# A change to a kernel

A Trainium2 kernel in Tile for eight cores. Each change is traced through the code before it is run; then its result is given, and at the end why.

## The inputs

From the reference program:

~~~python
kernel_name = 'mk_xattn_seq_d2_seqx_r8_cdd753'
~~~

The reference program's inputs, by name, type and shape, before any split over the cores:

~~~text
x: bfloat16 [8, 128, 256]
ctx_2048: bfloat16 [8, 128, 256]
L0_xattn_ln1_w: bfloat16 [256]
L0_xattn_ln1_b: bfloat16 [256]
L0_xattn_ln2_w: bfloat16 [256]
L0_xattn_ln2_b: bfloat16 [256]
L0_xattn_maa_x: bfloat16 [256]
L0_xattn_maa_w1: bfloat16 [256, 160]
L0_xattn_maa_w2: bfloat16 [5, 32, 256]
L0_xattn_maa_stack: bfloat16 [5, 256]
L0_xattn_time_decay: bfloat16 [256]
L0_xattn_decay_w1: bfloat16 [256, 64]
L0_xattn_decay_w2: bfloat16 [64, 256]
L0_xattn_faaaa: bfloat16 [32, 8]
L0_xattn_Wr: bfloat16 [256, 256]
L0_xattn_Wk: bfloat16 [256, 256]
L0_xattn_Wv: bfloat16 [256, 256]
L0_xattn_Wg: bfloat16 [256, 256]
L0_xattn_Wo: bfloat16 [256, 256]
L0_xattn_gn_w: bfloat16 [256]
L0_xattn_gn_b: bfloat16 [256]
L0_xattn_ffn_maa_k: bfloat16 [256]
L0_xattn_ffn_maa_r: bfloat16 [256]
L0_xattn_ffn_Wk: bfloat16 [256, 256]
L0_xattn_ffn_Wr: bfloat16 [256, 256]
L0_xattn_ffn_Wv: bfloat16 [256, 256]
L1_xattn_Wqkv0: bfloat16 [3072, 128]
L1_xattn_Wqkv1: bfloat16 [3072, 128]
L1_xattn_Winj0: bfloat16 [3072, 128]
L1_xattn_Winj1: bfloat16 [3072, 128]
L1_xattn_Wo: bfloat16 [128, 1024]
L1_xattn_bo: bfloat16 [128]
L1_xattn_r_w_bias: bfloat16 [16, 64]
~~~

## The kernel

This version passes the check below. Lines that stand in the diff are not repeated here, as marked.

~~~python
from concourse import mybir
import concourse.bass as bass
from concourse.masks import make_identity
AF = mybir.ActivationFunctionType
ALU = mybir.AluOpType
AX = mybir.AxisListType
BF = mybir.dt.bfloat16
FH = mybir.dt.float16
F32 = mybir.dt.float32
ET = mybir.EngineType
def input_shard_spec():
    c = ("core_a", "core_b", "hbm")
    return {"x": (c, None, None), "ctx_2048": (c, None, None)}
def kernel(tc, ins, outs):
    with tc.sbuf_pool(name="sb", bufs=1) as sb, tc.psum_pool(name="ps", bufs=1) as ps:
        with tc.manual_schedule(engines={ET.PE, ET.Activation, ET.DVE, ET.Pool, ET.SP}):
            _body(tc, ins, outs, sb, ps)
def _body(tc, ins, outs, sb, ps):
    nc = tc.nc
    ins = {k: v[tuple(slice(None) for _ in v.shape)] for k, v in ins.items()}
    P0 = "L0_xattn_"
    P1 = "L1_xattn_"
# ... lines 23 to 29 stand in the diff
    def mms(lst, start=True, stop=True):
        n = len(lst)
        for i, (o, l, r) in enumerate(lst):
            mm(o, l, r, start and i == 0, stop and i == n - 1)
    def v2(ap):
        return ap.rearrange("p (a t) -> p a t", a=2)
    xin = ins["x"][0]
    ctx = ins["ctx_2048"][0]
    def load_vec(eng, name, src, n):
        t = T([128, n], BF, name)
        with nc.allow_non_contiguous_dma(reason="small vector"):
            eng.dma_start(out=t[:], in_=src.rearrange("(a p) -> p a", p=128))
        return t
    def load_T(name, src):
        r, c = src.shape
# ... lines 45 to 51 stand in the diff
    SP.dma_start(out=x[:], in_=xin)
    mw1 = T([128, 2, 160], BF, "mw1")
# ... lines 54 to 80 stand in the diff
    WvT = load_T("WvT", ins[P0 + "Wv"])
# ... lines 82 to 87 stand in the diff
    tdec = load_vec(G, "tdec", ins[P0 + "time_decay"], 2)
    s0 = T([128, 2, 8], BF, "s0")
# ... lines 90 to 166 stand in the diff
    mms([(pw[:, 0:128], dw1[:, e, :], cur[e]) for e in range(2)], stop=False)
    def feat(pf, WT, src, start, stop):
        mms([(pf[:, o * 128:(o + 1) * 128], WT[:, e, o * 128:(o + 1) * 128], src[e]) for o in range(2) for e in range(2)], start, stop)
    xm = {}
    def pm_mm(f, b):
        pm = bank(b, f"pm{f}")
        l = []
        for e in range(2):
            o = pm[:, e * 128:(e + 1) * 128]
            if f < 4:
                l.append((o, w2A[:, f, e * 128:(e + 1) * 128], xA[:]))
            l.append((o, w2B[:, f, e * 128:(e + 1) * 128], xB[:]))
        mms(l)
        return pm
    def xm_tt(f, pm):
# ... lines 182 to 217 stand in the diff
        mms([(pv[:, d * 128:(d + 1) * 128], sel[:, dh * 4 + d, :], vT[:, Ti, :]) for d in range(4)])
        return pv
    pv0 = vexp(0, 0)
    pm3 = pm_mm(3, 2)
    prT = bank(7, "prT")
    feat(prT, WrT, cur, True, False)
    pv1 = vexp(1, 3)
    V.tensor_tensor(ae[0][:, 0:4, 1:128], pv0[:].rearrange("p (d t) -> p d t", d=4)[:, :, 0:127],
                    kT[:, 0:1, 0:127].to_broadcast([128, 4, 127]), ALU.mult)
    xm_tt(3, pm3)
    ve = {}
    def ve_copy(c, pv):
        ve[c] = T([128, 4, 128], BF, f"ve{c}")
        A.copy(ve[c][:], pv[:].rearrange("p (d t) -> p d t", d=4))
    def ae_tt(eng, c):
        Ti, dh = c // 2, c % 2
# ... lines 234 to 247 stand in the diff
    def scan(c):
        Ti, dh = c // 2, c % 2
        S[c] = T([128, 4, 128], BF, f"S{c}")
        V.tensor_tensor_scan(S[c][:].rearrange("p a b -> p (a b)"), wext[Ti][:].rearrange("p a b -> p (a b)"),
                             ae[Ti][:, dh * 4:dh * 4 + 4, :].rearrange("p a b -> p (a b)"), 0.0, ALU.mult, ALU.add)
# ... lines 253 to 336 stand in the diff
    rwf = T([128, 8], F32, "rwf")
# ... lines 338 to 392 stand in the diff
        l = []
        for w in range(2):
# ... lines 395 to 416 stand in the diff
    def qk_z(p):
        l = []
        for w in range(2):
# ... lines 420 to 436 stand in the diff
            for par in range(2):
                r0 = par * 64
                mm(s1b[p][par][:, it * 256:(it + 1) * 256], qT[p][r0:r0 + 64, it * 128:(it + 1) * 128], kT1[p][r0:r0 + 64, :], it == 0, it == 1)
    def maxes(p):
# ... lines 441 to 454 stand in the diff
                mm(s2b[p][par][:, jt * 256:(jt + 1) * 256], kT1[p][r0:r0 + 64, jt * 128:(jt + 1) * 128], qT[p][r0:r0 + 64, :], jt == 0)
        for par in range(2):
            r0 = par * 64
            mm(v2(s2b[p][par][:]), hot[r0:r0 + 64, :],
               mT[p][r0:r0 + 64].rearrange("p a b -> p (a b)")[:, None, :].to_broadcast([64, 2, 256]), stop=True)
    def exps(p):
        for par in range(2):
# ... lines 462 to 468 stand in the diff
            for it in range(2):
                o = (it * 2 + par) * 65
                for jt in range(2):
                    mm(po[p][:, o:o + 65], Pt[h][:, jt, it * 128:(it + 1) * 128], v1[:, jt, h, :], n == 0, n == 7)
                    n += 1
    def norm(p):
        ov = po[p][:, 0:260].rearrange("p (g d) -> p g d", d=65)
# ... lines 476 to 535 stand in the diff
            V.tensor_scalar(yh[:, it, :], py[:, it * 128:(it + 1) * 128], mv3[:, it, 0:1], rs3[:, it:it + 1], ALU.subtract, ALU.mult)
            PE.transpose(pyt[:, it, :], yh[:, it, :], idh[:])
        V.tensor_copy(mine[:].rearrange("p (a b) -> p a b", a=2), pyt[:])
        cc.remote_dma_broadcast_einops(every[:], mine[:], remote_sem=recv, repeat="R p f -> S p R f")
        cc.wait_inc(recv, 16, acquire=[every[:]])
    SP.dma_start(out=outs[0][:].rearrange("b p l -> p b l"), in_=every[:])
~~~

## The check

Each version is built for the chip and then run in the instruction-level simulator with its race detector on. The run must end, and the outputs must be finite and agree with the reference within bounds. A version can fail by a data race, a semaphore race, a deadlock, NaN or inf, wrong values, a read of memory that it has not written, or a refusal by the build. The simulator fills memory that was never written with NaN and refuses most reads of bytes that still belong to an earlier tile. Tile gives a tile its slot at its first write; tiles of one tag take their slots in the order in which the code first writes them, while other ready work may be reordered; a deadlock over slots is found when the kernel is built.

## Change 1, to the kernel above

~~~diff
--- before.py
+++ after.py
@@ -23,7 +23,8 @@
     V, A, G, PE, SP = nc.vector, nc.scalar, nc.gpsimd, nc.tensor, nc.sync
     def T(shape, dt, name):
         return sb.tile(shape, dt, name=name)
-    def bank(i, name, shape=(128, 512), dt=F32):
+    def bank(i, name, shape=None, dt=F32):
+        shape = shape or (128, 512)
         return ps.tile(list(shape), dt, name=name, tag=f"b{i}")
     def mm(o, l, r, start=False, stop=False):
         PE.matmul(o, l, r, start=start, stop=stop, skip_group_check=True)
@@ -45,7 +46,12 @@
         t = T([128, c // 128, r], BF, name)
         SP.dma_start_transpose(t[:], src)
         return t
-    A.preload_act_table(AF.Sqrt)
+    dmy = T([128, 512], BF, "dmy")
+    V.memset(dmy[:], 0.0)
+    def fill(t, n, cols=512):
+        for _ in range(n):
+            mm(t[:, 0:cols], dmy[:, 0:128], dmy[:, 0:cols], True, True)
+    A.preload_act_table(AF.Abs_reciprocal_sqrt)
     idf = T([128, 128], F32, "idf")
     make_identity(nc, idf[:])
     x = T([128, 256], BF, "x")
@@ -54,27 +60,37 @@
     A.dma_start(out=mw1[:], in_=ins[P0 + "maa_w1"].rearrange("(a p) c -> p a c", p=128))
     ln1w = load_vec(SP, "ln1w", ins[P0 + "ln1_w"], 2)
     ln1b = load_vec(A, "ln1b", ins[P0 + "ln1_b"], 2)
-    mx_x = load_vec(A, "mx_x", ins[P0 + "maa_x"], 2)
+    mx_x = load_vec(G, "mx_x", ins[P0 + "maa_x"], 2)
+    prev1 = load_vec(G, "prev1", ctx[1], 2)
     w2f = T([128, 256], BF, "w2f")
-    A.dma_start(out=w2f[:], in_=ins[P0 + "maa_w2"][0:4].flatten_outer_dims())
-    prev1 = load_vec(G, "prev1", ctx[1], 2)
+    G.dma_start(out=w2f[:], in_=ins[P0 + "maa_w2"][0:4].flatten_outer_dims())
     eps = T([128, 1], F32, "eps")
     V.memset(eps[:], 1e-5)
+    xB = T([128, 128], FH, "xB")
+    V.memset(xB[:], 0.0)
+    V.memset(xB[32:33, :], 1.0)
+    hsel = T([128, 16], BF, "hsel")
+    with nc.allow_low_precision(reason="exact 0/1"):
+        V.tensor_reduce(hsel[:], idf[:].rearrange("p (h d) -> p h d", d=8), AX.X, ALU.add)
+    blk = T([128, 128], BF, "blk")
+    V.tensor_copy(blk[:].rearrange("p (h d) -> p h d", d=8), hsel[:, :, None].to_broadcast([128, 16, 8]))
+    idb = T([128, 128], BF, "idb")
+    V.tensor_copy(idb[:], idf[:])
+    idh = T([128, 128], FH, "idh")
+    V.tensor_copy(idh[:], idf[:])
     w2B = T([128, 5, 256], BF, "w2B")
     V.memset(w2B[:], 0.0)
-    A.dma_start(out=w2B[0:32, 4, :], in_=ins[P0 + "maa_w2"][4])
-    A.dma_start(out=w2B[32:33, :, :], in_=ins[P0 + "maa_stack"].rearrange("(o f) e -> o f e", o=1))
+    msk = T([128, 4], F32, "msk")
+    V.tensor_reduce(msk[:], idf[:].rearrange("p (f c) -> p f c", f=4), AX.X, ALU.add)
+    R = T([128, 1032], BF, "R")
+    A.activation(R[:, 0:1024].rearrange("p (d m) -> p d m", d=8), blk[:, None, :].to_broadcast([128, 8, 128]), AF.Copy, scale=-0.125)
+    sel = T([128, 8, 128], BF, "sel")
+    A.activation(sel[:].rearrange("p d (h k) -> p d h k", k=8),
+                 idb[:].rearrange("p (h d) -> p d h", d=8)[:, :, :, None].to_broadcast([128, 8, 16, 8]), AF.Copy)
     dw1 = T([128, 2, 128], BF, "dw1")
     V.memset(dw1[:, :, 64:128], 0.0)
     dw2 = T([128, 256], BF, "dw2")
     V.memset(dw2[64:128, :], 0.0)
-    xB = T([128, 128], FH, "xB")
-    V.memset(xB[:], 0.0)
-    V.memset(xB[32:33, :], 1.0)
-    mB = T([128, 2, 256], FH, "mB")
-    mA = T([128, 2, 256], FH, "mA")
-    V.memset(mA[:, :, 160:256], 0.0)
-    V.memset(mB[:, :, 160:256], 0.0)
     wext = [T([128, 4, 128], F32, f"wext{i}") for i in range(2)]
     for i in range(2):
         V.memset(wext[i][:, :, 0:1], 0.0)
@@ -82,6 +98,8 @@
     WkT = load_T("WkT", ins[P0 + "Wk"])
     WrT = load_T("WrT", ins[P0 + "Wr"])
     WgT = load_T("WgT", ins[P0 + "Wg"])
+    G.dma_start(out=w2B[0:32, 4, :], in_=ins[P0 + "maa_w2"][4])
+    G.dma_start(out=w2B[32:33, :, :], in_=ins[P0 + "maa_stack"].rearrange("(o f) e -> o f e", o=1))
     with nc.allow_non_contiguous_dma(reason="small rows"):
         G.dma_start(out=dw1[:, :, 0:64], in_=ins[P0 + "decay_w1"].rearrange("(a p) c -> p a c", p=128))
     G.dma_start(out=dw2[0:64, :], in_=ins[P0 + "decay_w2"])
@@ -90,77 +108,61 @@
     with nc.allow_non_contiguous_dma(reason="state"):
         G.dma_start(out=s0[:], in_=ctx[2:10, :].flatten().rearrange("(T p d) -> p T d", p=128, d=8))
     uvec = load_vec(G, "uvec", ins[P0 + "faaaa"].flatten(), 2)
-    gnw = T([128, 256], BF, "gnw")
-    G.dma_start(out=gnw[:], in_=ins[P0 + "gn_w"].rearrange("(o f) -> o f", o=1).to_broadcast([128, 256]))
-    gnb = T([128, 256], BF, "gnb")
-    G.dma_start(out=gnb[:], in_=ins[P0 + "gn_b"].rearrange("(o f) -> o f", o=1).to_broadcast([128, 256]))
+    gnw = load_vec(G, "gnw", ins[P0 + "gn_w"], 2)
+    gnb = load_vec(G, "gnb", ins[P0 + "gn_b"], 2)
     WoT = load_T("WoT", ins[P0 + "Wo"])
     FkT = load_T("FkT", ins[P0 + "ffn_Wk"])
+    fmk = load_vec(SP, "fmk", ins[P0 + "ffn_maa_k"], 2)
     FrT = load_T("FrT", ins[P0 + "ffn_Wr"])
+    fmr = load_vec(SP, "fmr", ins[P0 + "ffn_maa_r"], 2)
+    u = T([128, 256], BF, "u")
+    SP.dma_start(out=u[:], in_=ctx)
     FvT = load_T("FvT", ins[P0 + "ffn_Wv"])
-    fmk = load_vec(SP, "fmk", ins[P0 + "ffn_maa_k"], 2)
-    fmr = load_vec(SP, "fmr", ins[P0 + "ffn_maa_r"], 2)
     ln2w = load_vec(SP, "ln2w", ins[P0 + "ln2_w"], 2)
     ln2b = load_vec(SP, "ln2b", ins[P0 + "ln2_b"], 2)
     prev0 = load_vec(SP, "prev0", ctx[0], 2)
-    u = T([128, 256], BF, "u")
-    SP.dma_start(out=u[:], in_=ctx)
     rwb = load_vec(SP, "rwb", ins[P1 + "r_w_bias"].flatten(), 8)
     bo = load_vec(SP, "bo", ins[P1 + "bo"], 1)
     Wi = [load_T(f"Wi{c}", ins[P1 + f"Winj{c}"]) for c in range(2)]
     Wq = [load_T(f"Wq{c}", ins[P1 + f"Wqkv{c}"]) for c in range(2)]
     W1oT = load_T("W1oT", ins[P1 + "Wo"])
-    idb = T([128, 128], BF, "idb")
-    V.tensor_copy(idb[:], idf[:])
-    idh = T([128, 128], FH, "idh")
-    V.tensor_copy(idh[:], idf[:])
-    msk = T([128, 4], F32, "msk")
-    V.tensor_reduce(msk[:], idf[:].rearrange("p (f c) -> p f c", f=4), AX.X, ALU.add)
-    hsel = T([128, 16], BF, "hsel")
-    with nc.allow_low_precision(reason="exact 0/1"):
-        V.tensor_reduce(hsel[:], idf[:].rearrange("p (h d) -> p h d", d=8), AX.X, ALU.add)
-    blk = T([128, 128], BF, "blk")
-    V.tensor_copy(blk[:].rearrange("p (h d) -> p h d", d=8), hsel[:, :, None].to_broadcast([128, 16, 8]))
+    pt = bank(0, "pt")
+    fill(pt, 7)
     st = T([128, 6], F32, "st")
     mv = T([128, 2], F32, "mv")
-    sd = T([128, 1], F32, "sd")
     rs = T([128, 1], F32, "rs")
+    V.tensor_scalar(R[:].rearrange("p (d r) -> p d r", r=129)[:, :, 0:128].rearrange("p d (h e) -> p d h e", e=8)[:, :, :, 0],
+                    hsel[:, None, :].to_broadcast([128, 8, 16]), 0.875, None, ALU.mult)
     V.bn_stats(st[:], x[:])
     V.bn_aggr(mv[:], st[:])
-    A.activation(sd[:], mv[:, 1:2], AF.Sqrt, bias=eps[:])
-    A.preload_act_table(AF.Exp)
-    lnw = T([128, 2], F32, "lnw")
-    V.tensor_copy(lnw[:], ln1w[:])
-    mxf = T([128, 2, 2], F32, "mxf")
-    V.tensor_copy(mxf[:, 0, :], mx_x[:])
-    V.tensor_scalar(mxf[:, 1, :], mx_x[:], -1.0, 1.0, ALU.mult, ALU.add)
-    V.reciprocal(rs[:], sd[:])
+    A.activation(rs[:], mv[:, 1:2], AF.Abs_reciprocal_sqrt, bias=eps[:])
+    bc = T([128, 128], BF, "bc")
+    V.scalar_tensor_tensor(bc[:], blk[:], -0.125, idb[:], ALU.mult, ALU.add)
     xh = T([128, 256], FH, "xh")
     V.tensor_scalar(xh[:], x[:], mv[:, 0:1], rs[:], ALU.subtract, ALU.mult)
+    mxf = T([128, 2], F32, "mxf")
+    V.tensor_copy(mxf[:], mx_x[:])
     xe = T([128, 2, 130], FH, "xe")
     V.tensor_copy(xe[:, :, 1], prev1[:])
-    w2A = T([128, 4, 256], BF, "w2A")
+    mB = T([128, 2, 160], FH, "mB")
     for e in range(2):
-        A.activation(mB[:, e, 0:160], mw1[:, e, :], AF.Copy, scale=mxf[:, 0, e:e + 1])
-    pt = bank(0, "pt")
+        A.activation(mB[:, e, :], mw1[:, e, :], AF.Copy, scale=mxf[:, e:e + 1])
+    A.preload_act_table(AF.Exp)
     mms([(pt[:, e * 128:(e + 1) * 128], xh[:, e * 128:(e + 1) * 128], idh[:]) for e in range(2)])
-    V.tensor_scalar(xe[:, 1, 2:130], pt[:, 128:256], ln1w[:, 1:2], ln1b[:, 1:2], ALU.mult, ALU.add)
-    A.activation(xe[:, 0, 2:130], pt[:, 0:128], AF.Identity, bias=ln1b[:, 0:1], scale=lnw[:, 0:1])
-    V.tensor_tensor(mA[:, :, 0:160], mw1[:], mB[:, :, 0:160], ALU.subtract)
+    for e in range(2):
+        V.tensor_scalar(xe[:, e, 2:130], pt[:, e * 128:(e + 1) * 128], ln1w[:, e:e + 1], ln1b[:, e:e + 1], ALU.mult, ALU.add)
     cur = [xe[:, e, 2:130] for e in range(2)]
-    prv = [xe[:, e, 1:129] for e in range(2)]
     sx = T([128, 2, 128], FH, "sx")
     V.tensor_tensor(sx[:], xe[:, :, 1:129], xe[:, :, 2:130], ALU.subtract)
     pl = bank(1, "pl")
-    l = []
-    for o in range(2):
-        for e in range(2):
-            l.append((pl[:, o * 128:(o + 1) * 128], mA[:, e, o * 128:(o + 1) * 128], cur[e]))
-            l.append((pl[:, o * 128:(o + 1) * 128], mB[:, e, o * 128:(o + 1) * 128], prv[e]))
-    mms(l)
+    fill(pl, 2, 256)
+    ln = [(pl[0:(128, 32)[o], o * 128:(o + 1) * 128], w_[:, e, o * 128:min(160, o * 128 + 128)], s_[e])
+          for w_, s_ in ((mw1, cur), (mB, [sx[:, 0, :], sx[:, 1, :]])) for o in range(2) for e in range(2)]
+    mms(ln)
     xA = T([128, 128], FH, "xA")
     A.activation(xA[:], pl[:, 0:128], AF.Tanh)
     A.activation(xB[0:32, :], pl[0:32, 128:256], AF.Tanh)
+    w2A = T([128, 4, 256], BF, "w2A")
     for f in (1, 2, 0, 3):
         V.tensor_scalar(w2A[:, f, :], w2f[:], msk[:, f:f + 1], None, ALU.mult)
     pw = bank(0, "pw")
@@ -182,36 +184,33 @@
         t = T([128, 2, 128], FH, f"xm{f}")
         V.tensor_tensor(t[:], v2(pm[:, 0:256]), sx[:], ALU.mult)
         xm[f] = [t[:, e, :] for e in range(2)]
+    pvT = bank(5, "pvT")
+    feat(pvT, WvT, cur, True, False)
     pm1 = pm_mm(1, 2)
     pm2 = pm_mm(2, 3)
-    pvT = bank(5, "pvT")
-    feat(pvT, WvT, cur, True, False)
+    pm0 = pm_mm(0, 4)
     xm_tt(1, pm1)
     xm_tt(2, pm2)
+    xm_tt(0, pm0)
+    ae = [T([128, 8, 128], BF, f"ae{i}") for i in range(2)]
+    for i in range(2):
+        V.tensor_copy(ae[i][:, :, 0], s0[:, i, :])
     mms([(pw[:, 0:128], dw1[:, e, :], xm[1][e]) for e in range(2)], start=False)
     dwT = T([128, 128], FH, "dwT")
     A.activation(dwT[:], pw[:, 0:128], AF.Tanh)
-    pm0 = pm_mm(0, 4)
     feat(pvT, WvT, xm[2], False, True)
     vT = T([128, 2, 128], FH, "vT")
     A.copy(vT[:], v2(pvT[:, 0:256]))
-    xm_tt(0, pm0)
     pw2 = bank(1, "pw2")
     mms([(pw2[:, i * 128:(i + 1) * 128], dw2[:, i * 128:(i + 1) * 128], dwT[:]) for i in range(2)])
     e1 = T([128, 2, 128], F32, "e1")
     A.activation(e1[:, 0, :], pw2[:, 0:128], AF.Exp, bias=tdec[:, 0:1])
-    sel = T([128, 8, 128], BF, "sel")
-    V.tensor_copy(sel[:].rearrange("p d (h k) -> p d h k", k=8),
-                  idb[:].rearrange("p (h d) -> p d h", d=8)[:, :, :, None].to_broadcast([128, 8, 16, 8]))
     pkT = bank(6, "pkT")
     feat(pkT, WkT, cur, True, False)
     feat(pkT, WkT, xm[0], False, True)
     A.activation(wext[0][:, :, 1:128], e1[:, 0:1, 0:127].to_broadcast([128, 4, 127]), AF.Exp, scale=-1.0)
     kT = T([128, 2, 128], FH, "kT")
     V.tensor_copy(kT[:], v2(pkT[:, 0:256]))
-    ae = [T([128, 8, 128], BF, f"ae{i}") for i in range(2)]
-    for i in range(2):
-        V.tensor_copy(ae[i][:, :, 0], s0[:, i, :])
     def vexp(c, b):
         Ti, dh = c // 2, c % 2
         pv = bank(b, f"pv{c}")
@@ -234,14 +233,14 @@
         eng.tensor_tensor(ae[Ti][:, dh * 4:dh * 4 + 4, 1:128], ve[c][:, :, 0:127],
                           kT[:, Ti:Ti + 1, 0:127].to_broadcast([128, 4, 127]), ALU.mult)
     ve_copy(1, pv1)
+    pm4 = pm_mm(4, 4)
     feat(prT, WrT, xm[3], False, True)
-    pm4 = pm_mm(4, 4)
+    pv2 = vexp(2, 5)
+    pv3 = vexp(3, 0)
     rT = T([128, 2, 128], BF, "rT")
     A.copy(rT[:], v2(prT[:, 0:256]))
-    pv2 = vexp(2, 5)
-    pv3 = vexp(3, 0)
+    ve_copy(2, pv2)
     A.activation(e1[:, 1, :], pw2[:, 128:256], AF.Exp, bias=tdec[:, 1:2])
-    ve_copy(2, pv2)
     A.activation(wext[1][:, :, 1:128], e1[:, 1:2, 0:127].to_broadcast([128, 4, 127]), AF.Exp, scale=-1.0)
     S = {}
     pr = {}
@@ -253,84 +252,93 @@
     def prod(c):
         pr[c] = T([128, 4, 128], BF, f"pr{c}")
         V.tensor_tensor(pr[c][:], S[c][:], rT[:, c // 2:c // 2 + 1, :].to_broadcast([128, 4, 128]), ALU.mult)
-    R = T([128, 1032], BF, "R")
-    patt = bank(6, "patt")
+    patt = [bank(6 + i, f"patt{i}") for i in range(2)]
     def red(c):
         Ti, dh = c // 2, c % 2
         for d in range(4):
             o = (dh * 4 + d) * 128
-            mm(patt[:, Ti * 128:(Ti + 1) * 128], pr[c][:, d, :], R[:, o:o + 128], start=(c == 0 and d == 0))
+            mm(patt[Ti][:, 0:128], pr[c][:, d, :], R[:, o:o + 128], start=False, stop=(dh == 1 and d == 3))
+    blkU = T([128, 2, 128], BF, "blkU")
+    for i in range(2):
+        G.tensor_scalar(blkU[:, i, :], blk[:], uvec[:, i:i + 1], None, ALU.mult)
+    lnw2 = T([128, 2], F32, "lnw2")
+    mxs = []
+    for p in range(8):
+        m = T([128, 2, 128], BF, f"mx{p}")
+        G.memset(m[:], 0.0)
+        mxs.append(m)
+    v1 = T([128, 2, 16, 65], FH, "v1")
+    G.memset(v1[:, :, :, 64:65], 1.0)
+    hot = T([128, 128], BF, "hot")
+    G.memset(hot[:], 0.0)
+    G.memset(hot[0:1, :], 1.0)
+    G.memset(hot[64:65, :], 1.0)
+    gnf = T([128, 2, 2], F32, "gnf")
+    G.tensor_scalar(gnf[:, 0, :], gnw[:], 0.5, None, ALU.mult)
+    G.tensor_scalar(gnf[:, 1, :], gnb[:], 0.5, None, ALU.mult)
     scan(0)
     ae_tt(V, 1)
     xm_tt(4, pm4)
-    V.tensor_scalar(R[:, 0:1024].rearrange("p (d m) -> p d m", d=8), blk[:, None, :].to_broadcast([128, 8, 128]), -0.125, None, ALU.mult)
-    V.tensor_scalar(R[:].rearrange("p (d r) -> p d r", r=129)[:, :, 0:128].rearrange("p d (h e) -> p d h e", e=8)[:, :, :, 0],
-                    hsel[:, None, :].to_broadcast([128, 8, 16]), 0.875, None, ALU.mult)
-    prod(0)
-    scan(1)
     pg = bank(2, "pg")
-    mms([(pg[:, 0:256], cur[e], WgT[:, e, :]) for e in range(2)] + [(pg[:, 0:256], xm[4][e], WgT[:, e, :]) for e in range(2)])
+    feat(pg, WgT, cur, True, False)
+    feat(pg, WgT, xm[4], False, True)
     ve_copy(3, pv3)
-    th = T([128, 256], F32, "th")
-    A.activation(th[:], pg[:, 0:256], AF.Tanh, scale=0.5)
-    yg = T([128, 256], F32, "yg")
-    A.copy(yg[:], pg[:, 0:256])
-    A.preload_act_table(AF.Sqrt)
-    red(0)
-    blkU = T([128, 2, 128], BF, "blkU")
-    for i in range(2):
-        G.tensor_scalar(blkU[:, i, :], blk[:], uvec[:, i:i + 1], None, ALU.mult)
-    bc = T([128, 128], BF, "bc")
-    V.scalar_tensor_tensor(bc[:], blk[:], -0.125, idb[:], ALU.mult, ALU.add)
     ae_tt(G, 2)
     rk = T([128, 2, 128], BF, "rk")
     G.tensor_tensor(rk[:], rT[:], kT[:], ALU.mult)
     ae_tt(G, 3)
-    pc = bank(7, "pc")
+    th = T([128, 256], F32, "th")
+    A.activation(th[:], pg[:, 0:256], AF.Tanh, scale=0.5)
+    A.preload_act_table(AF.Abs_reciprocal_sqrt)
+    prod(0)
+    scan(1)
+    pc = bank(3, "pc")
     mms([(pc[:, i * 128:(i + 1) * 128], blkU[:, i, :], rk[:, i, :]) for i in range(2)])
-    prod(1)
-    scan(2)
-    red(1)
     cx = T([128, 2, 128], FH, "cx")
     A.copy(cx[:], v2(pc[:, 0:256]))
     cv = T([128, 2, 128], BF, "cv")
     G.tensor_tensor(cv[:], cx[:], vT[:], ALU.mult)
-    g2 = T([128, 256], F32, "g2")
-    V.scalar_tensor_tensor(g2[:], th[:], 1.0, yg[:], ALU.add, ALU.mult)
+    pn = [bank((0, 5)[i], f"pn{i}") for i in range(2)]
+    g2T = T([128, 2, 128], FH, "g2T")
+    V.scalar_tensor_tensor(g2T[:].rearrange("p a b -> p (a b)"), th[:], 1.0, pg[:, 0:256], ALU.add, ALU.mult)
+    prod(1)
+    scan(2)
+    for i in range(2):
+        mm(patt[i][:, 0:128], cv[:, i, :], bc[:], start=True)
+    red(0)
+    red(1)
+    WoW = [T([128, 2, 256], FH, f"WoW{i}") for i in range(2)]
+    for i in range(2):
+        for e in range(2):
+            A.activation(WoW[i][:, e, :], WoT[:, e, :], AF.Copy, scale=gnf[:, i, e:e + 1])
+    px1 = bank(1, "px1")
+    mms([(px1[:, 0:256], idb[:], x[:])] + [(px1[:, 0:256], g2T[:, e, :], WoW[1][:, e, :]) for e in range(2)], stop=False)
     prod(2)
     scan(3)
+    sq = T([128, 2, 128], F32, "sq")
+    vs = T([128, 2, 16], F32, "vs")
+    rg = T([128, 2, 16], F32, "rg")
+    nrm = T([128, 2, 128], FH, "nrm")
+    agT = T([128, 2, 128], FH, "agT")
+    def gn_a(i):
+        A.activation(sq[:, i, :], patt[i][:, 0:128], AF.Square)
+        V.tensor_reduce(vs[:, i, :], sq[:, i, :].rearrange("p (h d) -> p h d", d=8), AX.X, ALU.add)
+        A.activation(rg[:, i, :], vs[:, i, :], AF.Abs_reciprocal_sqrt, bias=eps[:], scale=0.125)
+    def gn_b(i):
+        V.tensor_tensor(nrm[:, i, :].rearrange("p (h d) -> p h d", d=8), patt[i][:, 0:128].rearrange("p (h d) -> p h d", d=8),
+                        rg[:, i, :, None].to_broadcast([128, 16, 8]), ALU.mult)
+        mm(pn[i][:, 0:128], nrm[:, i, :], idh[:], True, True)
+    def gn_c(i):
+        V.tensor_tensor(agT[:, i, :], pn[i][:, 0:128], g2T[:, i, :], ALU.mult)
+        mm(px1[:, 0:256], agT[:, i, :], WoW[0][:, i, :], stop=(i == 1))
+    fill(pn[0], 3)
     red(2)
-    for i in range(2):
-        mm(patt[:, i * 128:(i + 1) * 128], cv[:, i, :], bc[:])
-    gw = T([128, 256], F32, "gw")
-    V.scalar_tensor_tensor(gw[:], g2[:], 0.5, gnw[:], ALU.mult, ALU.mult)
-    gb = T([128, 256], FH, "gb")
     prod(3)
-    red(3)
-    V.scalar_tensor_tensor(gb[:], g2[:], 0.5, gnb[:], ALU.mult, ALU.mult)
-    px1 = bank(1, "px1")
-    mm(px1[:, 0:256], idb[:], x[:], start=True)
-    pagt = bank(0, "pagt")
-    mms([(pagt[:, e * 128:(e + 1) * 128], gb[:, e * 128:(e + 1) * 128], idh[:]) for e in range(2)], stop=False)
-    sq = T([128, 256], F32, "sq")
-    A.activation(sq[:], patt[:, 0:256], AF.Square)
-    vs = T([128, 32], F32, "vs")
-    V.tensor_reduce(vs[:], sq[:].rearrange("p (h d) -> p h d", d=8), AX.X, ALU.add)
-    sdg = T([128, 32], F32, "sdg")
-    A.activation(sdg[:], vs[:], AF.Sqrt, bias=eps[:], scale=0.125)
-    ag0 = T([128, 256], F32, "ag0")
-    V.tensor_tensor(ag0[:], patt[:, 0:256], gw[:], ALU.mult)
-    rg = T([128, 32], F32, "rg")
-    V.reciprocal(rg[:], sdg[:])
-    ag = T([128, 256], FH, "ag")
-    V.tensor_tensor(ag[:].rearrange("p (h d) -> p h d", d=8), ag0[:].rearrange("p (h d) -> p h d", d=8),
-                    rg[:, :, None].to_broadcast([128, 32, 8]), ALU.mult)
-    mms([(pagt[:, e * 128:(e + 1) * 128], ag[:, e * 128:(e + 1) * 128], idh[:]) for e in range(2)], start=False)
-    agT = T([128, 2, 128], FH, "agT")
-    A.copy(agT[:, 0, :], pagt[:, 0:128])
-    V.tensor_copy(agT[:, 1, :], pagt[:, 128:256])
-    mms([(px1[:, 0:256], agT[:, e, :], WoT[:, e, :]) for e in range(2)], start=False)
-    lnw2 = T([128, 2], F32, "lnw2")
+    fk = [T([128, 2, 256], FH, f"fk{i}") for i in range(2)]
+    fr = [T([128, 2, 256], FH, f"fr{i}") for i in range(2)]
+    fmf = T([128, 2, 2], F32, "fmf")
+    G.tensor_copy(fmf[:, 0, :], fmk[:])
+    G.tensor_copy(fmf[:, 1, :], fmr[:])
     G.tensor_copy(lnw2[:], ln2w[:])
     xe2 = T([128, 2, 130], FH, "xe2")
     G.tensor_copy(xe2[:, :, 1], prev0[:])
@@ -338,55 +346,23 @@
     G.tensor_scalar(rwf[:], rwb[:], 0.125, None, ALU.mult)
     bof = T([128, 1], F32, "bof")
     G.tensor_copy(bof[:], bo[:])
-    fk = [T([128, 2, 256], FH, f"fk{i}") for i in range(2)]
-    fr = [T([128, 2, 256], FH, f"fr{i}") for i in range(2)]
-    for (AB, W_, m_) in ((fk, FkT, fmk), (fr, FrT, fmr)):
+    for j, (AB, W_) in enumerate(((fk, FkT), (fr, FrT))):
         for e in range(2):
-            G.tensor_scalar(AB[1][:, e, :], W_[:, e, :], m_[:, e:e + 1], None, ALU.mult)
+            A.activation(AB[1][:, e, :], W_[:, e, :], AF.Copy, scale=fmf[:, j, e:e + 1])
         G.tensor_tensor(AB[0][:], W_[:], AB[1][:], ALU.subtract)
-    mxs = []
-    for p in range(8):
-        m = T([128, 2, 128], BF, f"mx{p}")
-        G.memset(m[:], 0.0)
-        mxs.append(m)
-    v1 = T([128, 2, 16, 65], FH, "v1")
-    G.memset(v1[:, :, :, 64:65], 1.0)
+    A.activation(sq[:, 0, :], patt[0][:, 0:128], AF.Square)
+    red(3)
+    A.activation(sq[:, 1, :], patt[1][:, 0:128], AF.Square)
+    for i in range(2):
+        V.tensor_reduce(vs[:, i, :], sq[:, i, :].rearrange("p (h d) -> p h d", d=8), AX.X, ALU.add)
+        A.activation(rg[:, i, :], vs[:, i, :], AF.Abs_reciprocal_sqrt, bias=eps[:], scale=0.125)
+    fill(pn[0], 2)
+    gn_b(0)
+    gn_b(1)
+    gn_c(0)
+    gn_c(1)
     def uc(c):
         return u[:, c * 128:(c + 1) * 128]
-    st2 = T([128, 6], F32, "st2")
-    mv2 = T([128, 2], F32, "mv2")
-    sd2 = T([128, 1], F32, "sd2")
-    rs2 = T([128, 1], F32, "rs2")
-    V.bn_stats(st2[:], px1[:, 0:256])
-    V.bn_aggr(mv2[:], st2[:])
-    A.activation(sd2[:], mv2[:, 1:2], AF.Sqrt, bias=eps[:])
-    A.preload_act_table(AF.Exp)
-    V.reciprocal(rs2[:], sd2[:])
-    xh2 = T([128, 256], FH, "xh2")
-    V.tensor_scalar(xh2[:], px1[:, 0:256], mv2[:, 0:1], rs2[:], ALU.subtract, ALU.mult)
-    pt2 = bank(2, "pt2")
-    mms([(pt2[:, e * 128:(e + 1) * 128], xh2[:, e * 128:(e + 1) * 128], idh[:]) for e in range(2)])
-    V.tensor_scalar(xe2[:, 0, 2:130], pt2[:, 0:128], ln2w[:, 0:1], ln2b[:, 0:1], ALU.mult, ALU.add)
-    A.activation(xe2[:, 1, 2:130], pt2[:, 128:256], AF.Identity, bias=ln2b[:, 1:2], scale=lnw2[:, 1:2])
-    cur2 = [xe2[:, e, 2:130] for e in range(2)]
-    prv2 = [xe2[:, e, 1:129] for e in range(2)]
-    pk = bank(3, "pk")
-    l = []
-    for o in range(2):
-        for e in range(2):
-            l.append((pk[:, o * 128:(o + 1) * 128], fk[0][:, e, o * 128:(o + 1) * 128], cur2[e]))
-            l.append((pk[:, o * 128:(o + 1) * 128], fk[1][:, e, o * 128:(o + 1) * 128], prv2[e]))
-    mms(l)
-    prr = bank(5, "prr")
-    mms([(prr[:, 0:256], cur2[e], fr[0][:, e, :]) for e in range(2)] + [(prr[:, 0:256], prv2[e], fr[1][:, e, :]) for e in range(2)])
-    r1 = T([128, 2, 128], FH, "r1")
-    V.tensor_scalar(r1[:], v2(pk[:, 0:256]), 0.0, 0.7071067811865476, ALU.max, ALU.mult)
-    kk = T([128, 2, 128], FH, "kk")
-    V.tensor_tensor(kk[:], r1[:], r1[:], ALU.mult)
-    thr = T([128, 256], F32, "thr")
-    A.activation(thr[:], prr[:, 0:256], AF.Tanh, scale=0.5)
-    pkv = bank(4, "pkv")
-    mms([(pkv[:, 0:256], kk[:, e, :], FvT[:, e, :]) for e in range(2)])
     pj = {}
     def qk_u(p, b):
         pj[p] = bank(b, f"pq{p}")
@@ -395,22 +371,52 @@
             o0 = w * 1024 + p * 128
             l += [(pj[p][:, w * 256 + c * 128:w * 256 + (c + 1) * 128], Wi[c][:, 0, o0:o0 + 128], uc(c)) for c in range(2)]
         mms(l, stop=False)
+    st2 = T([128, 6], F32, "st2")
+    mv2 = T([128, 2], F32, "mv2")
+    rs2 = T([128, 1], F32, "rs2")
+    V.bn_stats(st2[:], px1[:, 0:256])
+    V.bn_aggr(mv2[:], st2[:])
+    A.activation(rs2[:], mv2[:, 1:2], AF.Abs_reciprocal_sqrt, bias=eps[:])
+    A.preload_act_table(AF.Exp)
+    xh2 = T([128, 256], FH, "xh2")
+    V.tensor_scalar(xh2[:], px1[:, 0:256], mv2[:, 0:1], rs2[:], ALU.subtract, ALU.mult)
+    pt2 = bank(2, "pt2")
+    fill(pt2, 4)
+    mms([(pt2[:, e * 128:(e + 1) * 128], xh2[:, e * 128:(e + 1) * 128], idh[:]) for e in range(2)])
+    V.tensor_scalar(xe2[:, 0, 2:130], pt2[:, 0:128], ln2w[:, 0:1], ln2b[:, 0:1], ALU.mult, ALU.add)
+    A.activation(xe2[:, 1, 2:130], pt2[:, 128:256], AF.Identity, bias=ln2b[:, 1:2], scale=lnw2[:, 1:2])
+    cur2 = [xe2[:, e, 2:130] for e in range(2)]
+    prv2 = [xe2[:, e, 1:129] for e in range(2)]
+    pk = bank(3, "pk")
+    l = []
+    for e in range(2):
+        for o in range(2):
+            l.append((pk[:, o * 128:(o + 1) * 128], fk[0][:, e, o * 128:(o + 1) * 128], cur2[e]))
+            l.append((pk[:, o * 128:(o + 1) * 128], fk[1][:, e, o * 128:(o + 1) * 128], prv2[e]))
+    mms(l)
+    prr = bank(5, "prr")
+    mms([(prr[:, 0:256], cur2[e], fr[0][:, e, :]) for e in range(2)] + [(prr[:, 0:256], prv2[e], fr[1][:, e, :]) for e in range(2)])
+    kk = T([128, 2, 128], FH, "kk")
+    r1 = T([128, 2, 128], FH, "r1")
+    V.tensor_scalar(r1[:], v2(pk[:, 0:256]), 0.0, None, ALU.max)
+    V.tensor_tensor(kk[:], r1[:], r1[:], ALU.mult)
+    thr = T([128, 256], F32, "thr")
+    A.activation(thr[:], prr[:, 0:256], AF.Tanh, scale=0.5)
+    pkv = bank(4, "pkv")
+    mms([(pkv[:, 0:256], kk[:, e, :], FvT[:, e, :]) for e in range(2)])
     qk_u(0, 6)
     qk_u(1, 7)
     tmp = T([128, 256], F32, "tmp")
     V.scalar_tensor_tensor(tmp[:], thr[:], 1.0, pkv[:, 0:256], ALU.add, ALU.mult)
     z = T([128, 256], FH, "z")
-    V.tensor_tensor(z[:], tmp[:], px1[:, 0:256], ALU.add)
+    V.scalar_tensor_tensor(z[:], tmp[:], 0.5, px1[:, 0:256], ALU.mult, ALU.add)
     zb = T([128, 256], FH, "zb")
     G.tensor_scalar(zb[:], z[:], bof[:], None, ALU.add)
     every = T([128, 8, 256], BF, "every")
     mine = T([128, 256], BF, "mine")
-    hot = T([128, 128], BF, "hot")
-    G.memset(hot[:], 0.0)
-    G.memset(hot[0:1, :], 1.0)
-    G.memset(hot[64:65, :], 1.0)
     def zc(c):
         return z[:, c * 128:(c + 1) * 128]
+    b4 = bank(4, "po_tm")
     qT, kT1 = {}, {}
     attn = T([128, 8, 2, 128], FH, "attn")
     attT = T([128, 8, 256], FH, "attT")
@@ -420,17 +426,20 @@
             o0 = w * 1024 + p * 128
             l += [(pj[p][:, w * 256 + c * 128:w * 256 + (c + 1) * 128], Wq[c][:, 0, o0:o0 + 128], zc(c)) for c in range(2)]
         mms(l, start=False)
-    def qk_evac(p):
+    def q_evac(p):
         qT[p] = T([128, 256], FH, f"q{p}")
         A.activation(qT[p][:], pj[p][:, 0:256], AF.Identity, bias=rwf[:, p:p + 1], scale=0.125)
+    def k_evac(p):
         kT1[p] = T([128, 256], FH, f"k{p}")
         V.tensor_copy(kT1[p][:], pj[p][:, 256:512])
-    def v_proj(hf, c, b):
-        pvv = bank(b, f"pvv{hf}{c}")
+    pvv = {}
+    def v_mm(hf, c):
+        pvv[hf, c] = bank(7, f"pvv{hf}{c}")
         o0 = 2048 + hf * 512
-        mms([(pvv[:], uc(c), Wi[c][:, 0, o0:o0 + 512]), (pvv[:], zc(c), Wq[c][:, 0, o0:o0 + 512])])
-        A.copy(v1[:, c, hf * 8:(hf + 1) * 8, 0:64], pvv[:].rearrange("p (h d) -> p h d", d=64))
-    s1b, s2b, po, mT, Pt = {}, {}, {}, {}, {}
+        mms([(pvv[hf, c][:], uc(c), Wi[c][:, 0, o0:o0 + 512]), (pvv[hf, c][:], zc(c), Wq[c][:, 0, o0:o0 + 512])])
+    def v_evac(hf, c):
+        A.copy(v1[:, c, hf * 8:(hf + 1) * 8, 0:64], pvv[hf, c][:].rearrange("p (h d) -> p h d", d=64))
+    s1b, s2b, po, mT, Pt, pmx, ptt = {}, {}, {}, {}, {}, {}, {}
     def s1(p):
         s1b[p] = [bank((2 * p + par) % 3, f"s1_{p}_{par}") for par in range(2)]
         for it in range(2):
@@ -441,14 +450,15 @@
         with nc.allow_low_precision(reason="max rounded to bf16"):
             for par in range(2):
                 V.tensor_reduce(mxs[p][:, :, 64 * par], s1b[p][par][:].rearrange("p (i j) -> p i j", i=2), AX.X, ALU.max, negate=True)
-    def tm(p, b):
-        pm = bank(b, f"pmx{p}", (128, 2, 128), BF)
+    def tm(p):
+        pmx[p] = b4[:, 384:512].bitcast(BF).rearrange("p (a b) -> p a b", a=2)
         for it in range(2):
-            PE.transpose(pm[:, it, :], mxs[p][:, it, :], idb[:])
+            PE.transpose(pmx[p][:, it, :], mxs[p][:, it, :], idb[:])
+    def tm_evac(eng, p):
         mT[p] = T([128, 2, 128], BF, f"mT{p}")
-        V.tensor_copy(mT[p][:], pm[:])
+        (A.copy if eng is A else V.tensor_copy)(mT[p][:], pmx[p])
     def s2(p):
-        s2b[p] = [bank(3 + par, f"s2_{p}_{par}") for par in range(2)]
+        s2b[p] = [bank((3, 5)[par], f"s2_{p}_{par}") for par in range(2)]
         for jt in range(2):
             for par in range(2):
                 r0 = par * 64
@@ -462,7 +472,7 @@
             Pt[2 * p + par] = T([128, 2, 256], BF, f"P{2 * p + par}")
             A.activation(Pt[2 * p + par][:], v2(s2b[p][par][:]), AF.Exp)
     def pv(p):
-        po[p] = bank(5, f"po{p}")
+        po[p] = b4[:, 0:260]
         n = 0
         for par in range(2):
             h = 2 * p + par
@@ -476,60 +486,69 @@
         rc = T([128, 4], F32, f"rc{p}")
         V.reciprocal(rc[:], ov[:, :, 64])
         V.tensor_tensor(attn[:, p].rearrange("p i (h d) -> p (i h) d", d=64), ov[:, :, 0:64], rc[:, :, None].to_broadcast([128, 4, 64]), ALU.mult)
-    def ptr(p, b):
-        pp = bank(b, f"ptr{p}", (128, 2, 128), FH)
+    def ptr(p):
+        ptt[p] = bank(7, f"ptr{p}", (128, 2, 128), FH)
         for it in range(2):
-            PE.transpose(pp[:, it, :], attn[:, p, it, :], idh[:])
-        A.copy(v2(attT[:, p, :]), pp[:])
+            PE.transpose(ptt[p][:, it, :], attn[:, p, it, :], idh[:])
+    def ptr_evac(p):
+        A.copy(v2(attT[:, p, :]), ptt[p][:])
     def collective_ctx():
         return tc.collective(replica_groups=[list(range(8))], shared_outs=[every[:]], sems=1)
     with collective_ctx() as cc:
         (recv,) = cc.sems
         qk_z(0)
-        qk_evac(0)
+        q_evac(0)
+        k_evac(0)
         qk_z(1)
-        qk_evac(1)
-        vu = [(0, 0), (0, 1), (1, 0), (1, 1)]
-        for s in range(1, 11):
-            if s - 1 < 8:
-                s1(s - 1)
-                maxes(s - 1)
+        q_evac(1)
+        k_evac(1)
+        py = None
+        for s in range(0, 11):
+            if s < 8:
+                s1(s)
+                maxes(s)
+            if 0 <= s - 1 < 8:
+                s2(s - 1)
+                exps(s - 1)
+            if s + 2 < 8:
+                qk_u(s + 2, 6)
+                qk_z(s + 2)
+            if 0 <= s - 3 < 8:
+                ptr(s - 3)
+                ptr_evac(s - 3)
             if 0 <= s - 2 < 8:
-                s2(s - 2)
-                exps(s - 2)
-            if s + 1 < 8:
-                qk_u(s + 1, 6)
-                qk_z(s + 1)
-                qk_evac(s + 1)
-            if s <= 2:
-                v_proj(0, s - 1, 7)
-            elif s <= 4 + 1 and s >= 4:
-                v_proj(1, s - 4, 7)
-            if 0 <= s - 3 < 8:
-                pv(s - 3)
-            if s - 1 < 8:
-                tm(s - 1, 7)
-            if 0 <= s - 3 < 8:
-                norm(s - 3)
-                ptr(s - 3, 6)
-            if s == 9:
-                A.preload_act_table(AF.Sqrt)
-        py = bank(0, "py")
-        l = [(py[:, it * 128:(it + 1) * 128], zb[:, it * 128:(it + 1) * 128], idh[:]) for it in range(2)]
-        for n in range(8):
-            for it in range(2):
-                l.append((py[:, it * 128:(it + 1) * 128], attT[:, n, it * 128:(it + 1) * 128], W1oT[:, n, :]))
-        mms(l)
+                pv(s - 2)
+            if s < 8:
+                tm(s)
+                tm_evac(A, s)
+            if s < 4:
+                v_mm(s // 2, s % 2)
+                v_evac(s // 2, s % 2)
+            if s + 2 < 8:
+                k_evac(s + 2)
+                q_evac(s + 2)
+            if 0 <= s - 2 < 8:
+                norm(s - 2)
+            if s == 8:
+                A.preload_act_table(AF.Abs_reciprocal_sqrt)
+            if s == 6:
+                py = bank(6, "py")
+                mms([(py[:, it * 128:(it + 1) * 128], zb[:, it * 128:(it + 1) * 128], idh[:]) for it in range(2)], stop=False)
+                for n in range(3):
+                    for it in range(2):
+                        mm(py[:, it * 128:(it + 1) * 128], attT[:, n, it * 128:(it + 1) * 128], W1oT[:, n, :])
+            if s >= 6:
+                n = s - 3
+                for it in range(2):
+                    mm(py[:, it * 128:(it + 1) * 128], attT[:, n, it * 128:(it + 1) * 128], W1oT[:, n, :], stop=(n == 7))
         st3 = T([128, 2, 6], F32, "st3")
         mv3 = T([128, 2, 2], F32, "mv3")
-        sd3 = T([128, 2], F32, "sd3")
         rs3 = T([128, 2], F32, "rs3")
         for it in range(2):
             V.bn_stats(st3[:, it, :], py[:, it * 128:(it + 1) * 128])
         for it in range(2):
             V.bn_aggr(mv3[:, it, :], st3[:, it, :])
-        A.activation(sd3[:], mv3[:, :, 1], AF.Sqrt, bias=eps[:])
-        V.reciprocal(rs3[:], sd3[:])
+        A.activation(rs3[:], mv3[:, :, 1], AF.Abs_reciprocal_sqrt, bias=eps[:])
         yh = T([128, 2, 128], FH, "yh")
         pyt = bank(1, "pyt", (128, 2, 128), FH)
         for it in range(2):
~~~

### Trace

1. Hunks in order.
- `bank`'s default shape is now written as `shape=None` with `shape = shape or (128, 512)`, the same shape as before. `dmy` and `fill` are added. The preload becomes `Abs_reciprocal_sqrt`.
- Loads change queue. `xB`, `hsel`, `blk`, `idb`, `idh`, `msk`, `R`, `sel` move early, `R` and `sel` to ScalarE. `mA` goes and `mB` shrinks to 160 columns.
- `gnw`/`gnb` become `[128, 2]` vectors.
- LN1 loses `sd`, `lnw`. `pl` is computed from `mw1`/`cur` and `mB`/`sx`.
- `pvT` (b5), `pm0` (b4), `pm4` (b4), `pv2`, `pv3`, `ae` are reordered.
- `patt` becomes two banks (6, 7), `pc` moves to b3, and `pn0`/`pn1` use b0/b5. The gate is transposed (`g2T`) and `WoW` is added.
- LN2 and FFN move, and the 0.5 moves from `kk` into `z`.
- `b4` holds both `po` and `pmx`. s2 uses banks 3 and 5, and the loop runs s = 0..10 with `py` in b6.

2. Token-shift algebra. The old sum was (mw1 − mB)·cur + mB·prv. The new one is mw1·cur + mB·`sx`, with `sx` = `xe[:, :, 1:129]` − `xe[:, :, 2:130]` = prv − cur, so it is equal. For o = 1 the weight slice is `128:min(160, 256)`, 32 columns, and the output is `pl[0:32, 128:256]`, which is all that `xB[0:32]` reads. Does it inherit bits from `fill(pl, 2, 256)`? The first entry of `ln` carries start on 128 partitions; the Trainium skill's PSUM page says that clears the whole bank over the quadrants written, so the o = 1 outputs overwrite first and then accumulate. Mixed operands (bf16 `mw1`, fp16 `cur`) have the types that `dw1` with `cur` already has.

3. Constants. `R[:, 0:1024]` is written on A from `blk`, then V writes 0.875 at d·129 + 8h, at most 903 + 120 = 1023. The later write overlaps the first, so Tile orders it; columns 1024 to 1031 are never read. `sel` reads `idb`, written by `V.tensor_copy(idb[:], idf[:])` above it. `w2B` is zeroed on V before its G DMAs, in code order. `dmy` is memset before any `fill`.

4. Removed names. `sd`, `lnw`, `sdg`, `yg`, `gw`, `ag`, `sd2`, `sd3`, `prv`: every printed use goes in the same hunks. `rs`, `rs2`, `rs3` are now written by `A.activation(..., AF.Abs_reciprocal_sqrt, bias=eps[:])`. Between the preloads A runs Copy, Square and this function, then Exp, Tanh and Identity after `preload_act_table(AF.Exp)`. The Trainium skill does not say which set holds this function; a missing table would be loaded by the build, which costs time only.

5. `patt` accumulation. `red` now never starts. Is something on the bank before it? PE code order is `mm(patt[i][:, 0:128], cv[:, i, :], bc[:], start=True)` for both i, then `red(0)`, `red(1)`, `red(2)`, `red(3)`. c = 0, 1 go to bank 6, c = 2, 3 to bank 7, so each start precedes its adds and clears no other group. `Square` of `patt[0]` runs beside `red(3)` in the other bank. `gn_a` is only defined; its three operations stand inline.

6. Gate layout. `feat(pg, WgT, cur, ...)` gives [channel, t], hence `g2T` is channel-major. `nrm` is [t, channel]; `mm(pn[i][:, 0:128], nrm[:, i, :], idh[:], True, True)` turns it to [channel, t]. `agT` = pn·g2T, against `WoW[0]` = WoT·0.5·gnw per in-channel partition. The bias part is `g2T` against `WoW[1]`. This matches the old 0.5·g2·(gnw·norm + gnb). `px1` starts once, with `idb`, and stops at gn_c(1).

7. FFN. kk is now relu², and tmp·0.5 + px1 restores the half. Each VectorE instruction here has one PSUM input (`pg`, `patt`, `pn`, `pkv`→`tmp`, then `px1`). GpSimd touches only SBUF tiles: `blkU`, `gnf`, `fmf`, `cv` from `cx`.

8. Slot order, bufs=1: does any old tile have an access after its successor's first write?
- b0: pt, pw (last read `dwT`), pv0 (`ae[0]`), pv3 (`ve_copy(3)`), pn0 (first written by `fill(pn[0], 3)`, last read gn_c(0)), then s1.
- b1: pl, pw2 (last read e1[:,1]), px1 (read by z), s1, pyt.
- b2: pm1, pm3, pg (read by g2T), pt2, s1.
- b3: pm2, pv1 (`ve_copy(1)`), pc (cx), pk, s2.
- b4: pm0 (`xm_tt(0)`), pm4 (`xm_tt(4)`), pkv (tmp), po_tm.
- b5: pvT, pv2 (`ve_copy(2)`), pn1, prr, s2.
- b6: pkT, patt0, pq0, pq2..pq7, py.
- b7: prT (rT), patt1, pq1, then pvv and ptr.

In each, the last read precedes the next first write in code; no cycle.

9. Loop.
- s = 0: s1(0) in banks 0 and 1; `qk_u(2, 6)` follows q_evac(0)/k_evac(0); tm(0); v(0,0) in b7 after pq1 is read.
- s = 1: s2(0) uses `mT[0]`; v(0,1).
- s = 2: pv(0) needs heads 0 and 1 for both jt, ready from s = 0, 1.
- s = 3: ptr(0) and its evacuation precede v_mm(1,1), all in b7.
- s = 5: pq7 is evacuated.
- s = 6: pv(4) uses heads 8, 9, filled at s = 2, 3. `py` takes b6, adds n = 0, 1, 2, whose `ptr_evac` ran at s = 3, 4, 5, then n = 3, just evacuated.
- s = 10: ptr(7), then n = 7 with stop. Each n is added once.

10. Shared bank b4. `po` is columns 0 to 259; `pmx` is columns 384 to 511, 512 bytes, which as bf16 is 2 × 128. Could a transpose, which clears the bank's bits, break an open `pv` group? All eight `pv(s-2)` matmuls are issued before `tm(s)`, and the skill's TensorE page has matmuls complete in program order, so the group is closed; data stays. Could A's `tm_evac`, V's `norm` and PE collide? All are accesses to the one tile `b4`, and Tile serializes same-bank pairs of engines within a tensor. The next `pv` start waits for `norm`. Bf16 runs are even and aligned, so each transposed element lands at its own address.

11. Space. `dmy` adds 1 KiB and `WoW` 2 KiB, while `mA`, `gw`, `gb`, `yg`, `ag0`, `ag` and the wide `gnw`/`gnb` go; growth is not a concern.

12. Weighing. No fault was found. The riskiest new access is the double use of `b4`, closed by `tm(s)` standing after the complete `pv(s - 2)` and by both being one tile. The residual doubt is the new activation function and the bitcast view. The forecast is a pass.

Verdict before the run: it passes the check (chance of passing: 80 in 100).

### Result

The version passed the check.

## Why change 1 passed

A near version deadlocked:

~~~text
concourse.bass_interp.DeadlockException: Deadlock detected!
Tile ptr0_755 (needed by I-756, InstMatmult from kernel.py::492) is waiting for a slot of tag 'b7' of pool 'ps' (bufs=1); all of that tag's slots are held by pvv11_752.
If the tiles on a line above must be live at the same time, raise bufs= for their tag or give some of them another tag.
Core 0, ins I-757, InstMatmult from kernel.py::492 deadlocked waiting for instruction I-756, InstMatmult from kernel.py::492 to start in instruction I-757
Core 0, ins I-758, InstMatmult from kernel.py::30 deadlocked waiting for instruction I-757, InstMatmult from kernel.py::492 to start in instruction I-758
[cut]
~~~

From that version to this one:

~~~diff
--- before.py
+++ after.py
@@ -514,8 +514,7 @@
                 qk_u(s + 2, 6)
                 qk_z(s + 2)
-            if s < 4:
-                v_mm(s // 2, s % 2)
             if 0 <= s - 3 < 8:
                 ptr(s - 3)
+                ptr_evac(s - 3)
             if 0 <= s - 2 < 8:
                 pv(s - 2)
@@ -524,7 +523,6 @@
                 tm_evac(A, s)
             if s < 4:
+                v_mm(s // 2, s % 2)
                 v_evac(s // 2, s % 2)
-            if 0 <= s - 3 < 8:
-                ptr_evac(s - 3)
             if s + 2 < 8:
                 k_evac(s + 2)
~~~

The change could most easily have broken on tag `b7`, where `v_mm` and `ptr` share one slot (bufs=1) under `manual_schedule`. Both run only at s = 3, with `v_mm(1, 1)` and `ptr(0)`.

In the near version `v_mm` stood before `ptr(s - 3)`, while `v_evac` stood after `tm_evac(A, s)`. The message names the pair: `ptr0_755`, needed by I-756, waits for tag `b7`, held by `pvv11_752`.

The rest of the cycle is read from the code and is likely, since the message is cut:
- TensorE stops at `ptr(0)`, so `tm(3)`, issued after it, does not run.
- ScalarE's `tm_evac(A, s)` waits for `tm(3)`.
- `v_evac(1, 1)`, the read that would free the slot, stands behind it on the same engine.

The passing order is `ptr`, `ptr_evac`, `pv`, `tm`, `tm_evac`, `v_mm`, `v_evac`. `ptr_evac(s - 3)` directly after `ptr(s - 3)` frees `b7` without needing any later matmul. `v_mm` now directly precedes its own `v_evac`.

The deciding rule is that a single-slot tag frees only after the old tile's last access. The message shows the slot still held by the old tile; that its release waits for every access to it is Tile's rule. The near deadlock came while the program was being built or simulated, so no chip run shows it.

The trace in hindsight. The decisive step is 9: "`ptr(0)` and its evacuation precede v_mm(1,1), all in b7", backed by step 8's test of last read against next first write for every tag. The pass settles, for the simulator, step 12's doubts about the `Abs_reciprocal_sqrt` function and the `bitcast(BF)` view, and step 10's sharing of `b4` by `po` and `pmx`. Step 4's remark that a missing table would be loaded by the build names no printed line of this code; the ScalarE page does say a back-end pass places such loads. Behaviour on a chip is not run.

To carry over. When two kinds of tile share a single-slot PSUM tag in a hand-scheduled loop, check in each trip where both occur that the first tile's evacuation stands before the second's first write, and that nothing ahead of that evacuation on its engine needs a matmul queued behind the second tile.
